# A change to a kernel

A Trainium2 kernel in Tile for eight cores. Each change is traced through the code before it is run; then its result is given, and at the end why.

## The inputs

From the reference program:

~~~python
kernel_name = 'mk_seq_postln_d1_jaxref_r8_d2a7df'
_drawn_inputs = setup_float32
def setup_float32(seed: int=0):
    np.random.seed(seed)
    _w = jnp.asarray
    def _L0_attn_setup():
        import jax, jax.numpy as jnp
        import numpy as np
        B, N, DIM = (2, 256, 128)
        H = 16
        HD = DIM // H
        key = jax.random.key(0)
        ks = jax.random.split(key, 4)
        x = jax.random.normal(ks[0], (B, N, DIM), dtype=jnp.float32)
        w_qkv = jax.random.normal(ks[1], (DIM, 3 * DIM), dtype=jnp.float32) / np.sqrt(DIM)
        w_proj = jax.random.normal(ks[2], (DIM, DIM), dtype=jnp.float32) / np.sqrt(DIM)
        b_proj = jax.random.normal(ks[3], (DIM,), dtype=jnp.float32) * 0.01
        return {'x': x, 'w_qkv': w_qkv, 'w_proj': w_proj, 'b_proj': b_proj}
    _L0_attn_in = _L0_attn_setup()
    def _L0_ffn_setup():
        import jax, jax.numpy as jnp
        import numpy as np
        D_MODEL = 128
        H_SHARED = 256
        H_ROUTED = 128
        N_EXPERTS = 8
        TOP_K = 2
        key = jax.random.key(0)
        ks = jax.random.split(key, 8)
        B, T = (2, 256)
        sc_d = 1.0 / np.sqrt(D_MODEL)
        sc_hs = 1.0 / np.sqrt(H_SHARED)
        sc_hr = 1.0 / np.sqrt(H_ROUTED)
        return {'x': jax.random.normal(ks[0], (B, T, D_MODEL), dtype=jnp.float32), 'router_w': jax.random.normal(ks[1], (N_EXPERTS, D_MODEL), dtype=jnp.float32) * sc_d, 'router_bias': jnp.zeros((N_EXPERTS,), dtype=jnp.float32), 'sw1': jax.random.normal(ks[2], (D_MODEL, H_SHARED), dtype=jnp.float32) * sc_d, 'sw3': jax.random.normal(ks[3], (D_MODEL, H_SHARED), dtype=jnp.float32) * sc_d, 'sw2': jax.random.normal(ks[4], (H_SHARED, D_MODEL), dtype=jnp.float32) * sc_hs, 'ew1': jax.random.normal(ks[5], (N_EXPERTS, D_MODEL, H_ROUTED), dtype=jnp.float32) * sc_d, 'ew2': jax.random.normal(ks[6], (N_EXPERTS, H_ROUTED, D_MODEL), dtype=jnp.float32) * sc_hr}
    _L0_ffn_in = _L0_ffn_setup()
    _d = {'L0_attn_x': _L0_attn_in['x'], 'L0_attn_w_qkv': _L0_attn_in['w_qkv'], 'L0_attn_w_proj': _L0_attn_in['w_proj'], 'L0_attn_b_proj': _L0_attn_in['b_proj'], 'L0_ffn_router_w': _L0_ffn_in['router_w'], 'L0_ffn_router_bias': _L0_ffn_in['router_bias'], 'L0_ffn_sw1': _L0_ffn_in['sw1'], 'L0_ffn_sw3': _L0_ffn_in['sw3'], 'L0_ffn_sw2': _L0_ffn_in['sw2'], 'L0_ffn_ew1': _L0_ffn_in['ew1'], 'L0_ffn_ew2': _L0_ffn_in['ew2']}
    _x0 = _d['L0_attn_x']
    _d['L0_attn_x'] = jax.random.normal(jax.random.fold_in(jax.random.key(0), 1), (8, 1024, 128), dtype=_x0.dtype)
    del _x0
    return _d
def setup_float32(seed=0):
    import zlib
    import numpy as np
    out = dict(_drawn_inputs(seed))
    spreads = {'L0_ffn_router_bias': (0.0, 0.1)}
    factors = {}
    for name, (base, spread) in spreads.items():
        noise = np.random.default_rng([zlib.crc32(name.encode()), seed]).standard_normal(out[name].shape)
        drawn = base * np.exp(spread * noise) if base else spread * noise
        out[name] = jnp.asarray(drawn.astype(out[name].dtype))
    for name, factor in factors.items():
        out[name] = (out[name] * factor).astype(out[name].dtype)
    return out
def setup_inputs():
    return {k: jnp.asarray(v).astype(jnp.bfloat16) for k, v in setup_float32(0).items()}
~~~

## The kernel

This version passes the check below. Lines that stand in the diff are not repeated here, as marked.

~~~python
import concourse.tile as tile
from concourse import bass, mybir
from concourse.masks import make_identity
from concourse.kernels.custom_comms.mesh import tile_mesh_allgather_device
# ... lines 5 to 19 stand in the diff
    nc = tc.nc
    out = outs[0]
# ... lines 22 to 44 stand in the diff
        nc.sync.dma_start(out=sw1[:], in_=ins["L0_ffn_sw1"][:, :])
        sw3 = cp.tile([128, 256], BF, name="sw3")
        nc.sync.dma_start(out=sw3[:], in_=ins["L0_ffn_sw3"][:, :])
        sw2 = cp.tile([128, 2, D], BF, name="sw2")
        nc.sync.dma_start(out=sw2[:], in_=ins["L0_ffn_sw2"].rearrange("(k p) d -> p k d", p=128))
        ew1 = cp.tile([128, E, 128], BF, name="ew1")
        nc.sync.dma_start(out=ew1[:], in_=ins["L0_ffn_ew1"].rearrange("e d h -> d e h"))
        ew2 = cp.tile([128, E, D], BF, name="ew2")
# ... lines 53 to 117 stand in the diff
                nc.vector.scalar_tensor_tensor(out=dst, in0=c[:], scalar=1.5, in1=dst, op0=OP.add, op1=OP.mult)
        def layernorm(dst, y, n):
            st = wp.tile([128, n, 6], F32, name="ln_st")
            mv = wp.tile([128, n, 2], F32, name="ln_mv")
            rs = wp.tile([128, n], F32, name="ln_rs")
            for t in range(n):
                nc.vector.bn_stats(out=st[:, t, :], in_=y[:, t, :])
            for t in range(n):
                nc.vector.bn_aggr(out=mv[:, t, :], in_=st[:, t, :])
            rsqrt(rs[:], mv[:, :, 1], n)
            for t in range(n):
                nc.vector.tensor_scalar(
# ... lines 130 to 312 stand in the diff
~~~

## The check

Each version is built for the chip and then run in the instruction-level simulator with its race detector on. The run must end, and the outputs must be finite and agree with the reference within bounds. A version can fail by a data race, a semaphore race, a deadlock, NaN or inf, wrong values, a read of memory that it has not written, or a refusal by the build. The simulator fills memory that was never written with NaN and refuses most reads of bytes that still belong to an earlier tile. Tile gives a tile its slot at its first write; tiles of one tag take their slots in the order in which the code first writes them, while other ready work may be reordered; a deadlock over slots is found when the kernel is built.

## Change 1, to the kernel above

~~~diff
--- before.py
+++ after.py
@@ -5,15 +5,23 @@
 BF = mybir.dt.bfloat16
 F32 = mybir.dt.float32
 I32 = mybir.dt.int32
+I16 = mybir.dt.int16
 ACTF = mybir.ActivationFunctionType
 OP = mybir.AluOpType
+ET = mybir.EngineType
 NT = 1024
 H = 16
 HD = 8
 D = 128
 E = 8
-SCALE = HD ** -0.5
-UPS = 3
+LOG2E = 1.4426950408889634
+LN2 = 0.6931471805599453
+QS = (HD ** -0.5) * LOG2E * 128.0
+ESC = LN2 / 128.0
+PA = 0.33203125
+PB = 0.66796875
+BLOCKS = [(0, 4), (4, 2), (6, 2)]
+NDVE = [[2, 8, 8, 8], [2, 2, 2, 2], [2, 2, 2, 0]]
 def input_shard_spec():
     return {"L0_attn_x": (("core_a", "core_b", "hbm"), None, None)}
 def kernel(tc, ins, outs):
@@ -22,23 +30,28 @@
     x = ins["L0_attn_x"]
     with (
         tc.sbuf_pool(name="const", bufs=1) as cp,
-        tc.sbuf_pool(name="pp", bufs=4) as pp,
+        tc.sbuf_pool(name="pp", bufs=8) as pp,
+        tc.sbuf_pool(name="dp", bufs=4) as dp,
         tc.sbuf_pool(name="work", bufs=2) as wp,
-        tc.psum_pool(name="ps", bufs=2) as ps,
+        tc.psum_pool(name="psa", bufs=2) as psa,
+        tc.psum_pool(name="psd", bufs=1) as psd,
         tc.psum_pool(name="pav", bufs=1) as pav,
-        tc.psum_pool(name="pm", bufs=1) as pm,
+        tc.psum_pool(name="pm", bufs=2) as pm,
+        tc.tile_pool(name="dr", bufs=2, space=bass.MemoryType.DRAM) as dr,
+        tc.manual_schedule(engines={ET.PE, ET.Activation}),
     ):
         X = cp.tile([128, 8, D], BF, name="X")
-        nc.sync.dma_start(out=X[:, 0:4, :], in_=x[0].rearrange("(p t) c -> p t c", t=8)[:, 0:4, :])
-        nc.scalar.dma_start(out=X[:, 4:8, :], in_=x[0].rearrange("(p t) c -> p t c", t=8)[:, 4:8, :])
+        xr = x[0].rearrange("(p t) c -> p t c", t=8)
         W = cp.tile([128, 384], BF, name="W")
-        nc.sync.dma_start(out=W[:], in_=ins["L0_attn_w_qkv"][:, :])
+        nc.sync.dma_start(out=X[:, 0:4, :], in_=xr[:, 0:4, :])
+        nc.scalar.dma_start(out=W[:], in_=ins["L0_attn_w_qkv"][:, :])
+        nc.sync.dma_start(out=X[:, 4:8, :], in_=xr[:, 4:8, :])
         rw8 = cp.tile([8, 128], BF, name="rw8")
         nc.sync.dma_start(out=rw8[:], in_=ins["L0_ffn_router_w"][:, :])
         rbias = cp.tile([128, 8], BF, name="rbias")
         nc.sync.dma_start(out=rbias[:], in_=ins["L0_ffn_router_bias"][:].unsqueeze(0).to_broadcast([128, 8]))
-        bproj = cp.tile([128, D], BF, name="bproj")
-        nc.sync.dma_start(out=bproj[:], in_=ins["L0_attn_b_proj"][:].unsqueeze(0).to_broadcast([128, D]))
+        bproj = cp.tile([1, D], BF, name="bproj")
+        nc.sync.dma_start(out=bproj[:], in_=ins["L0_attn_b_proj"][:].unsqueeze(0))
         Wp = cp.tile([128, D], BF, name="Wp")
         nc.sync.dma_start(out=Wp[:], in_=ins["L0_attn_w_proj"][:, :])
         sw1 = cp.tile([128, 256], BF, name="sw1")
@@ -53,65 +66,60 @@
         nc.sync.dma_start(out=ew2[:], in_=ins["L0_ffn_ew2"].rearrange("e h d -> h e d"))
         ident = cp.tile([128, 128], BF, name="ident")
         make_identity(nc, ident[:])
+        Wpad = cp.tile([128, 2, H, 32], BF, name="Wpad")
+        nc.vector.memset(Wpad[:], 0.0)
         identf = cp.tile([128, 128], F32, name="identf")
         make_identity(nc, identf[:])
-        Wpad = cp.tile([128, 2, H, 32], BF, name="Wpad")
-        nc.vector.memset(Wpad[:], 0.0)
-        Va = cp.tile([128, 8, H, 9], BF, name="Va")
-        nc.vector.memset(Va[:], 1.0)
+        ones1 = cp.tile([1, 128], BF, name="ones1")
+        nc.vector.memset(ones1[:], 1.0)
         magic = cp.tile([128, 4], I32, name="magic")
         nc.vector.memset(magic[:], 0x5F3759DF)
-        nc.vector.tensor_copy(
-            out=Wpad[:, :, :, 0:8],
-            in_=W[:, 0:256].rearrange("c (q h d) -> c q h d", q=2, h=H),
-        )
+        Va = cp.tile([128, 8, H, 32], BF, name="Va")
+        nc.gpsimd.memset(Va[:], 1.0)
+        VA = cp.tile([128, 8, H, 32], BF, name="VA")
+        VB = cp.tile([128, 8, H, 32], BF, name="VB")
+        nc.gpsimd.memset(VA[:], PA)
+        nc.gpsimd.memset(VB[:], PB)
         xT = cp.tile([128, 8, 128], BF, name="xT")
-        for hf in range(2):
-            xps = ps.tile([128, 4, 128], BF, name="xps", tag="s")
-            for t in range(4):
-                nc.tensor.transpose(xps[:, t, :], X[:, hf * 4 + t, :], ident[:])
-            nc.vector.tensor_copy(out=xT[:, hf * 4:hf * 4 + 4, :], in_=xps[:])
         xTf = xT[:].rearrange("c t p -> c (t p)")
         QT = cp.tile([128, 4, NT], BF, name="QT")
         KT = cp.tile([128, 4, NT], BF, name="KT")
-        def emit_qk(g, qk, half, pool, tag, eng):
-            dst = QT if qk == 0 else KT
+        def xpose(hf, eng):
+            xps = pm.tile([128, 4, 128], BF, name="xps", tag="m")
+            for t in range(4):
+                nc.tensor.transpose(xps[:, t, :], X[:, hf * 4 + t, :], ident[:])
+            if eng == "a":
+                nc.scalar.copy(xT[:, hf * 4:hf * 4 + 4, :], xps[:])
+            else:
+                nc.vector.tensor_copy(out=xT[:, hf * 4:hf * 4 + 4, :], in_=xps[:])
+        def emit_qk(g, qk, half, eng, pool=pm, tag="m"):
             p = pool.tile([128, 512], F32, name="qkps", tag=tag)
             lhs = Wpad[:, qk, 4 * g:4 * g + 4, :].rearrange("c j d -> c (j d)")
             nc.tensor.matmul(p[:], lhsT=lhs, rhs=xTf[:, half * 512:half * 512 + 512], start=True, stop=True)
-            o = dst[:, g, half * 512:half * 512 + 512]
+            o = (QT if qk == 0 else KT)[:, g, half * 512:half * 512 + 512]
+            sc = QS if qk == 0 else 1.0
             if eng == "a":
-                nc.scalar.copy(o, p[:])
+                nc.scalar.activation(out=o, in_=p[:], func=ACTF.Copy, scale=sc)
+            elif qk == 0:
+                nc.vector.tensor_scalar(out=o, in0=p[:], scalar1=sc, scalar2=None, op0=OP.mult)
             else:
                 nc.vector.tensor_copy(out=o, in_=p[:])
-        emit_qk(0, 0, 0, ps, "s", "v")
-        emit_qk(0, 1, 0, ps, "s", "a")
-        emit_qk(0, 1, 1, pav, "av", "v")
-        for hf in range(2):
+        def emit_v(hf):
             vps = pm.tile([128, 4, 128], F32, name="vps", tag="m")
             for t in range(4):
                 nc.tensor.matmul(vps[:, t, :], lhsT=xT[:, hf * 4 + t, :], rhs=W[:, 256:384], start=True, stop=True)
-            nc.vector.tensor_copy(
-                out=Va[:, hf * 4:hf * 4 + 4, :, 0:8],
-                in_=vps[:].rearrange("p t (h d) -> p t h d", h=H),
-            )
-        xb = cp.tile([128, 8, D], F32, name="xb")
-        nc.gpsimd.tensor_add(out=xb[:], in0=X[:], in1=bproj[:].unsqueeze(1).to_broadcast([128, 8, D]))
-        rwT = cp.tile([128, 8], F32, name="rwT")
-        rwp = pm.tile([128, 8], BF, name="rwp", tag="m")
-        nc.tensor.transpose(rwp[:], rw8[:], ident[0:8, 0:8])
-        nc.vector.tensor_copy(out=rwT[:], in_=rwp[:])
-        rbf = cp.tile([128, 8], F32, name="rbf")
-        nc.vector.tensor_copy(out=rbf[:], in_=rbias[:])
+            k = slice(hf * 4, hf * 4 + 4)
+            nc.vector.tensor_copy(out=Va[:, k, :, 0:8], in_=vps[:].rearrange("p t (h d) -> p t h d", h=H))
+            nc.gpsimd.tensor_scalar(out=VA[:, k, :, 0:8], in0=Va[:, k, :, 0:8], scalar1=PA, scalar2=1.0, op0=OP.mult, op1=OP.mult)
+            nc.gpsimd.tensor_scalar(out=VB[:, k, :, 0:8], in0=Va[:, k, :, 0:8], scalar1=PB, scalar2=1.0, op0=OP.mult, op1=OP.mult)
         O = cp.tile([128, 8, H, HD], BF, name="O")
-        EV = cp.tile([128, 8, 8, D], BF, name="EV")
         def rsqrt(dst, var, n):
             a = wp.tile([128, n], F32, name="rs_a")
             nc.vector.tensor_scalar(out=a[:], in0=var, scalar1=1e-5, scalar2=None, op0=OP.add)
             b = wp.tile([128, n], I32, name="rs_b")
             nc.vector.tensor_scalar(out=b[:], in0=a[:].bitcast(I32), scalar1=1, scalar2=None, op0=OP.logical_shift_right)
             nc.vector.tensor_tensor(out=dst.bitcast(I32), in0=magic[:, 0:n], in1=b[:], op=OP.subtract)
-            for _ in range(3):
+            for _ in range(2):
                 c = wp.tile([128, n], F32, name="rs_c")
                 nc.vector.tensor_tensor(out=c[:], in0=dst, in1=dst, op=OP.mult)
                 nc.vector.scalar_tensor_tensor(out=c[:], in0=c[:], scalar=-0.5, in1=a[:], op0=OP.mult, op1=OP.mult)
@@ -130,183 +138,320 @@
                     out=dst[:, t, :], in0=y[:, t, :], scalar1=mv[:, t, 0:1], scalar2=rs[:, t:t + 1],
                     op0=OP.subtract, op1=OP.mult,
                 )
-        def ffn(qb, tail):
-            T = 4
-            tok = slice(qb * T, qb * T + T)
+        def ffn(t0, T, mode):
+            N = T * 128
+            ds = lambda i: bass.ts(i, 128)
+            sx = str(T)
             def bank(shape, dt, name):
-                if tail:
-                    return ps.tile(shape, dt, name=name, tag="s")
                 return pm.tile(shape, dt, name=name, tag="m")
             atp = bank([128, T, 128], BF, "atp")
             for t in range(T):
-                nc.tensor.transpose(atp[:, t, :], O[:, qb * T + t, :, :].rearrange("p h d -> p (h d)"), ident[:])
-            aT = wp.tile([128, T, 128], BF, name="aT")
+                nc.tensor.transpose(atp[:, t, :], O[:, t0 + t, :, :].rearrange("p h d -> p (h d)"), ident[:])
+            aT = wp.tile([128, T, 128], BF, name="aT" + sx)
             nc.vector.tensor_copy(out=aT[:], in_=atp[:])
-            yield
+            yield 2
             yp = bank([128, T, D], F32, "yp")
             for t in range(T):
-                nc.tensor.matmul(yp[:, t, :], lhsT=aT[:, t, :], rhs=Wp[:], start=True, stop=True)
-            y = wp.tile([128, T, D], F32, name="y")
-            nc.vector.tensor_add(out=y[:], in0=yp[:], in1=xb[:, tok, :])
-            yield
-            y1 = wp.tile([128, T, D], F32, name="y1")
-            layernorm(y1, y, T)
-            yield
+                nc.tensor.matmul(yp[:, t, :], lhsT=ident[:], rhs=X[:, t0 + t, :], start=True, stop=False)
+                nc.tensor.matmul(yp[:, t, :], lhsT=ones1[:], rhs=bproj[:], start=False, stop=False)
+                nc.tensor.matmul(yp[:, t, :], lhsT=aT[:, t, :], rhs=Wp[:], start=False, stop=True)
+            y1 = wp.tile([128, T, D], F32, name="y1" + sx, bufs=1)
+            layernorm(y1, yp, T)
+            yield 5
             ytp = bank([128, T, 128], F32, "ytp")
             for t in range(T):
                 nc.tensor.transpose(ytp[:, t, :], y1[:, t, :], identf[:])
-            yT = wp.tile([128, T * 128], BF, name="yT")
-            nc.vector.tensor_copy(out=yT[:], in_=ytp[:].rearrange("d t p -> d (t p)"))
-            yTf = wp.tile([128, T, 128], F32, name="yTf")
-            if tail:
-                nc.scalar.copy(yTf[:], ytp[:])
+            yT = wp.tile([128, N], BF, name="yT" + sx, bufs=1)
+            yTf = wp.tile([128, T, 128], F32, name="yTf" + sx, bufs=1)
+            if mode == "tail":
+                nc.scalar.copy(yT[:], ytp[:].rearrange("d t p -> d (t p)"))
+                nc.vector.tensor_copy(out=yTf[:], in_=ytp[:])
             else:
                 nc.vector.tensor_copy(out=yTf[:], in_=ytp[:])
-            yield
+                nc.gpsimd.tensor_copy(out=yT[:], in_=yTf[:].rearrange("d t p -> d (t p)"))
+            yield 3
             rp = bank([128, T, E], F32, "rp")
             for t in range(T):
                 nc.tensor.matmul(rp[:, t, :], lhsT=yTf[:, t, :], rhs=rwT[:], start=True, stop=True)
-            th = wp.tile([128, T, E], F32, name="th")
+            yield 1
+            th = wp.tile([128, T, E], F32, name="th" + sx)
             nc.scalar.activation(out=th[:], in_=rp[:], func=ACTF.Tanh, scale=0.5)
-            s = wp.tile([128, T, E], F32, name="s")
+            s = wp.tile([128, T, E], F32, name="s" + sx)
             nc.vector.tensor_scalar(out=s[:], in0=th[:], scalar1=0.5, scalar2=0.5, op0=OP.mult, op1=OP.add)
-            sel = wp.tile([128, T, E], F32, name="sel")
+            sel = wp.tile([128, T, E], F32, name="sel" + sx)
             nc.vector.tensor_tensor(out=sel[:], in0=s[:], in1=rbf[:].unsqueeze(1).to_broadcast([128, T, E]), op=OP.add)
-            top = wp.tile([128, T, 8], F32, name="top")
+            top = wp.tile([128, T, 8], F32, name="top" + sx)
             for t in range(T):
                 nc.vector.max(out=top[:, t, :], in_=sel[:, t, :])
             nc.vector.memset(top[:, :, 2:8], -3.0e38)
-            rep = wp.tile([128, T, E], F32, name="rep")
+            rep = wp.tile([128, T, E], F32, name="rep" + sx)
             for t in range(T):
                 nc.vector.match_replace(out=rep[:, t, :], in_to_replace=top[:, t, :], in_values=sel[:, t, :], imm_value=-3.3e38)
-            mask = wp.tile([128, T, E], F32, name="mask")
+            mask = wp.tile([128, T, E], F32, name="mask" + sx)
             nc.vector.tensor_tensor(out=mask[:], in0=rep[:], in1=sel[:], op=OP.not_equal)
-            gs = wp.tile([128, T, E], F32, name="gs")
+            gs = wp.tile([128, T, E], F32, name="gs" + sx)
             nc.vector.tensor_tensor(out=gs[:], in0=mask[:], in1=s[:], op=OP.mult)
-            den = wp.tile([128, T], F32, name="den")
+            den = wp.tile([128, T], F32, name="den" + sx)
             nc.vector.tensor_reduce(out=den[:], in_=gs[:], axis=mybir.AxisListType.X, op=OP.add)
-            ok = wp.tile([128, T], F32, name="ok")
+            ok = wp.tile([128, T], F32, name="ok" + sx)
             nc.vector.tensor_scalar(out=ok[:], in0=den[:], scalar1=1e-9, scalar2=None, op0=OP.is_gt)
-            de = wp.tile([128, T], F32, name="de")
+            de = wp.tile([128, T], F32, name="de" + sx)
             nc.vector.tensor_scalar(out=de[:], in0=den[:], scalar1=1e-9, scalar2=None, op0=OP.add)
-            rc = wp.tile([128, T], F32, name="rc")
+            rc = wp.tile([128, T], F32, name="rc" + sx)
             nc.vector.reciprocal(out=rc[:], in_=de[:])
             nc.vector.tensor_tensor(out=rc[:], in0=rc[:], in1=ok[:], op=OP.mult)
-            hh = wp.tile([128, T], F32, name="hh")
+            hh = wp.tile([128, T], F32, name="hh" + sx)
             nc.vector.tensor_scalar(out=hh[:], in0=ok[:], scalar1=-0.5, scalar2=0.5, op0=OP.mult, op1=OP.add)
-            c1 = wp.tile([128, T, E], F32, name="c1")
+            c1 = wp.tile([128, T, E], F32, name="c1" + sx)
             nc.vector.tensor_tensor(out=c1[:], in0=gs[:], in1=rc[:].unsqueeze(2).to_broadcast([128, T, E]), op=OP.mult)
-            c2 = wp.tile([128, T, E], F32, name="c2")
+            c2 = wp.tile([128, T, E], F32, name="c2" + sx)
             nc.vector.tensor_tensor(out=c2[:], in0=mask[:], in1=hh[:].unsqueeze(2).to_broadcast([128, T, E]), op=OP.mult)
-            comb = wp.tile([128, T, E], BF, name="comb")
+            comb = wp.tile([128, T, E], BF, name="comb" + sx)
             nc.vector.tensor_tensor(out=comb[:], in0=c1[:], in1=c2[:], op=OP.add)
-            yield
-            G = wp.tile([128, E, T * 128], BF, name="G")
-            if tail:
-                for e0 in range(0, E, 3):
-                    n = min(3, E - e0)
-                    hp = ps.tile([128, n, 512], F32, name="hp", tag="s")
-                    for i in range(n):
-                        nc.tensor.matmul(hp[:, i, :], lhsT=ew1[:, e0 + i, :], rhs=yT[:], start=True, stop=True)
-                    nc.scalar.activation(out=G[:, e0:e0 + n, :], in_=hp[:], func=ACTF.Gelu)
+            SH = wp.tile([128, 2, N], BF, name="SH" + sx, bufs=1)
+            def shared(k):
+                ap_ = bank([128, N], F32, "ap_")
+                nc.tensor.matmul(ap_[:], lhsT=sw1[:, k * 128:k * 128 + 128], rhs=yT[:], start=True, stop=True)
+                bp = bank([128, N], F32, "bp")
+                nc.tensor.matmul(bp[:], lhsT=sw3[:, k * 128:k * 128 + 128], rhs=yT[:], start=True, stop=True)
+                yield 1
+                ta = wp.tile([128, N], F32, name="ta" + sx, bufs=1)
+                nc.scalar.activation(out=ta[:], in_=ap_[:], func=ACTF.Tanh, scale=0.5)
+                u = wp.tile([128, N], F32, name="u" + sx, bufs=1)
+                nc.vector.scalar_tensor_tensor(out=u[:], in0=ta[:], scalar=1.0, in1=ap_[:], op0=OP.add, op1=OP.mult)
+                nc.vector.scalar_tensor_tensor(out=SH[:, k, :], in0=u[:], scalar=0.5, in1=bp[:], op0=OP.mult, op1=OP.mult)
+                yield 3
+            G = wp.tile([128, E, N], BF, name="G" + sx, bufs=1)
+            GC = wp.tile([128, E, N], BF, name="GC" + sx, bufs=1)
+            per = 1024 // N
+            def gelu_mm(e0):
+                hp = psa.tile([128, per, N], F32, name="hp" + sx, tag="s")
+                for i in range(per):
+                    nc.tensor.matmul(hp[:, i, :], lhsT=ew1[:, e0 + i, :], rhs=yT[:], start=True, stop=True)
+                return hp
+            def gelu_act(e0, hp):
+                nc.scalar.activation(out=G[:, e0:e0 + per, :], in_=hp[:], func=ACTF.Gelu)
+            def gelus():
+                for e0 in range(0, E, per):
+                    gelu_act(e0, gelu_mm(e0))
+            if mode == "tail":
+                yield 0
+                gelus()
+            for k in range(2):
+                yield from shared(k)
+            if mode == "tail":
+                for e in range(E):
+                    cb = bank([128, T, 128], F32, "cb")
+                    for t in range(T):
+                        nc.tensor.matmul(cb[:, t, :], lhsT=comb[:, t, e:e + 1].to_broadcast([128, 128]), rhs=ident[:], start=True, stop=True)
+                    nc.vector.tensor_tensor(out=GC[:, e, :], in0=G[:, e, :], in1=cb[:].rearrange("m t p -> m (t p)"), op=OP.mult)
             else:
-                hS = wp.tile([128, E, T * 128], BF, name="hS", bufs=1)
+                ctp = bank([T * E, 128], BF, "ctp")
+                nc.tensor.transpose(ctp[:], comb[:].rearrange("p t e -> p (t e)"), ident[:])
+                cts = wp.tile([T * E, 128], BF, name="cts" + sx)
+                nc.vector.tensor_copy(out=cts[:], in_=ctp[:])
+                cbd = dr.tile([T * E, 128], BF, name="cbd" + sx)
+                nc.sync.dma_start(out=cbd[:], in_=cts[:])
+                cbs = wp.tile([128, T, E, 128], BF, name="cbs" + sx, bufs=1)
+                nc.sync.dma_start(out=cbs[:].rearrange("q t e p -> q (t e) p"), in_=cbd[:].unsqueeze(0).to_broadcast([128, T * E, 128]))
+                if mode == "late":
+                    yield "late"
+                else:
+                    yield 6
+                if mode == "late":
+                    gelus()
+                else:
+                    for e0 in range(0, E, per):
+                        inject.append((lambda e0=e0: gelu_mm(e0), lambda hp, e0=e0: gelu_act(e0, hp)))
+                    yield 6
                 for e in range(E):
-                    hp = bank([128, 512], F32, "hp")
-                    nc.tensor.matmul(hp[:], lhsT=ew1[:, e, :], rhs=yT[:], start=True, stop=True)
-                    nc.vector.tensor_copy(out=hS[:, e, :], in_=hp[:])
-                    yield
-            SH = wp.tile([128, 2, T * 128], BF, name="SH")
-            for k in range(2):
-                ap_ = bank([128, 512], F32, "ap_")
-                nc.tensor.matmul(ap_[:], lhsT=sw1[:, k * 128:k * 128 + 128], rhs=yT[:], start=True, stop=True)
-                ta = wp.tile([128, 512], F32, name="ta")
-                nc.scalar.activation(out=ta[:], in_=ap_[:], func=ACTF.Tanh, scale=0.5)
-                u = wp.tile([128, 512], F32, name="u")
-                nc.vector.scalar_tensor_tensor(out=u[:], in0=ta[:], scalar=1.0, in1=ap_[:], op0=OP.add, op1=OP.mult)
-                yield
-                bp = bank([128, 512], F32, "bp")
-                nc.tensor.matmul(bp[:], lhsT=sw3[:, k * 128:k * 128 + 128], rhs=yT[:], start=True, stop=True)
-                nc.vector.scalar_tensor_tensor(out=SH[:, k, :], in0=u[:], scalar=0.5, in1=bp[:], op0=OP.mult, op1=OP.mult)
-                yield
-            if not tail:
-                nc.scalar.activation(out=G[:], in_=hS[:], func=ACTF.Gelu)
-            GC = wp.tile([128, E, T * 128], BF, name="GC")
-            for e in range(E):
-                cb = bank([128, T, 128], F32, "cb")
-                for t in range(T):
-                    nc.tensor.matmul(cb[:, t, :], lhsT=comb[:, t, e:e + 1].to_broadcast([128, 128]), rhs=ident[:], start=True, stop=True)
-                nc.vector.tensor_tensor(out=GC[:, e, :], in0=G[:, e, :], in1=cb[:].rearrange("m t p -> m (t p)"), op=OP.mult)
-                yield
-            op_ = (pav.tile([128, T, D], F32, name="op_", tag="av") if tail else bank([128, T, D], F32, "op_"))
-            for t in range(T):
+                    eng = nc.gpsimd if e % 3 == 2 else nc.vector
+                    eng.tensor_tensor(out=GC[:, e, :].rearrange("h (t p) -> h t p", t=T), in0=G[:, e, :].rearrange("h (t p) -> h t p", t=T), in1=cbs[:, :, e, :], op=OP.mult)
+                yield 6
+            op_ = bank([128, T, D], F32, "op_")
+            for t in range(T):
+                nc.tensor.matmul(op_[:, t, :], lhsT=yT[:, ds(t)], rhs=ident[:], start=True, stop=False)
                 for k in range(2):
-                    nc.tensor.matmul(op_[:, t, :], lhsT=SH[:, k, t * 128:t * 128 + 128], rhs=sw2[:, k, :], start=(k == 0), stop=False)
+                    nc.tensor.matmul(op_[:, t, :], lhsT=SH[:, k, ds(t)], rhs=sw2[:, k, :], start=False, stop=False)
                 for e in range(E):
-                    nc.tensor.matmul(op_[:, t, :], lhsT=GC[:, e, t * 128:t * 128 + 128], rhs=ew2[:, e, :], start=False, stop=(e == E - 1))
-            z = wp.tile([128, T, D], F32, name="z")
-            nc.vector.tensor_add(out=z[:], in0=op_[:], in1=y1[:])
-            yield
-            zo = wp.tile([128, T, D], BF, name="zo")
-            layernorm(zo, z, T)
-            ev = wp.tile([128, 8, T * D], BF, name="ev")
+                    nc.tensor.matmul(op_[:, t, :], lhsT=GC[:, e, ds(t)], rhs=ew2[:, e, :], start=False, stop=(e == E - 1))
+            zo = wp.tile([128, T, D], BF, name="zo" + sx)
+            layernorm(zo, op_, T)
+            ev = wp.tile([128, 8, T * D], BF, name="ev" + sx, bufs=1)
             tile_mesh_allgather_device(
                 tc, ev[:], zo[:].rearrange("p t c -> p (t c)"), "R p f -> S p R f", replica_groups=[list(range(8))])
             nc.sync.dma_start(
-                out=out.rearrange("r (p t) c -> p r t c", t=8)[:, :, tok, :],
+                out=out.rearrange("r (p t) c -> p r t c", t=8)[:, :, t0:t0 + T, :],
                 in_=ev[:].rearrange("p r (t c) -> p r t c", t=T))
-            yield
-        units = [(qb, g, kt, j) for qb in range(2) for g in range(4) for kt in range(8) for j in range(4)]
-        steps = [units[i:i + UPS] for i in range(0, len(units), UPS)]
+            yield 0
+        steps = []
+        for b, (t0, T) in enumerate(BLOCKS):
+            r = 4 // T
+            for g in range(4):
+                slots = [(b, g, kg, j) for kg in range(8 // r) for j in range(4)]
+                nd = NDVE[b][g]
+                lim = len(slots) - 4
+                dv = set()
+                for i in range(nd):
+                    dv.add(int((i + 0.5) * lim / nd))
+                acts = [s for i, s in enumerate(slots) if i not in dv]
+                dves = [(i, s) for i, s in enumerate(slots) if i in dv]
+                assert len(acts) % 2 == 0
+                for i in range(0, len(acts), 2):
+                    pos = slots.index(acts[i + 1])
+                    dd = []
+                    while dves and dves[0][0] <= pos:
+                        dd.append(dves.pop(0)[1])
+                    steps.append(dict(b=b, g=g, acts=acts[i:i + 2], dves=dd, last=(i + 2 >= len(acts))))
+                assert not dves
+        NS = len(steps)
         S = {}
+        def score(dst, slot):
+            b, g, kg, j = slot
+            t0, T = BLOCKS[b]
+            r, w = 4 // T, T * 128
+            R = slice(32 * j, 32 * j + 32)
+            for kk in range(r):
+                kt = kg * r + kk
+                nc.tensor.matmul(
+                    dst[:, kk * w:kk * w + w], lhsT=KT[R, g, kt * 128:kt * 128 + 128],
+                    rhs=QT[R, g, t0 * 128:t0 * 128 + w], start=True, stop=True)
         def scores(i):
+            t = psa.tile([128, 2, 512], F32, name="sc", tag="s")
+            for u, slot in enumerate(steps[i]["acts"]):
+                score(t[:, u, :], slot)
+            S[i] = t
+            SD[i] = []
+            for slot in steps[i]["dves"]:
+                td = psd.tile([128, 512], F32, name="sd", tag="d")
+                score(td[:], slot)
+                SD[i].append(td)
+        SD = {}
+        avt = {}
+        cnt = {}
+        def av(slot, rhs_list):
+            b, g, kg, j = slot
+            t0, T = BLOCKS[b]
+            r, w = 4 // T, T * 128
+            if (b, g) not in avt:
+                avt[(b, g)] = pav.tile([128, 512], F32, name="avt", tag="av")
+            A = avt[(b, g)]
+            h = 4 * g + j
+            for kk in range(r):
+                kt = kg * r + kk
+                c = cnt.get((b, g, j), 0)
+                cnt[(b, g, j)] = c + 1
+                for n, (V, P) in enumerate(rhs_list):
+                    nc.tensor.matmul(
+                        A[32 * j:32 * j + 32, 0:w], lhsT=V[:, kt, h, :], rhs=P[:, kk * w:kk * w + w],
+                        start=(c == 0 and n == 0), stop=(c == 7 and n == len(rhs_list) - 1),
+                        tile_position=(0, 32 * j))
+        def finish_group(b, g):
+            t0, T = BLOCKS[b]
+            w = T * 128
+            A = avt.pop((b, g))
+            As = wp.tile([128, 512], BF, name="As")
+            nc.vector.tensor_copy(out=As[:, 0:w], in_=A[:, 0:w])
+            return As
+        def finish_group2(b, g, As):
+            t0, T = BLOCKS[b]
+            tp = pm.tile([128, T, 4, 32], BF, name="tp", tag="m")
+            for t in range(T):
+                nc.tensor.transpose(tp[:, t, :, :].rearrange("p j d -> p (j d)"), As[:, t * 128:t * 128 + 128], ident[:])
+            rec = wp.tile([128, T, 4, 1], F32, name="rec" + str(T))
+            nc.vector.reciprocal(out=rec[:], in_=tp[:, :, :, 8:9])
+            nc.vector.tensor_tensor(
+                out=O[:, t0:t0 + T, 4 * g:4 * g + 4, :], in0=tp[:, :, :, 0:8],
+                in1=rec[:].to_broadcast([128, T, 4, 8]), op=OP.mult)
+        inject = []
+        inflight = []
+        nxt = [0]
+        def prefetch():
+            if inject:
+                mm, act = inject.pop(0)
+                inflight.append((None, act, mm()))
+            elif nxt[0] < NS:
+                scores(nxt[0])
+                inflight.append((nxt[0], None, None))
+                nxt[0] += 1
+        xpose(0, "v")
+        nc.vector.tensor_copy(
+            out=Wpad[:, :, :, 0:8],
+            in_=W[:, 0:256].rearrange("c (q h d) -> c q h d", q=2, h=H),
+        )
+        emit_qk(0, 0, 0, "v", psd, "d")
+        emit_qk(0, 1, 0, "a", pav, "av")
+        prefetch()
+        prefetch()
+        xpose(1, "v")
+        emit_v(0)
+        emit_qk(0, 1, 1, "v")
+        pend = [lambda: emit_v(1)]
+        for g in range(1, 4):
+            for a in ((0, 0), (1, 0), (1, 1)):
+                pend.append(lambda g=g, a=a: emit_qk(g, a[0], a[1], "v"))
+        for g in range(4):
+            pend.append(lambda g=g: emit_qk(g, 0, 1, "v"))
+        rwT = cp.tile([128, 8], F32, name="rwT")
+        rbf = cp.tile([128, 8], F32, name="rbf")
+        def misc_setup():
+            rwp = pm.tile([128, 8], BF, name="rwp", tag="m")
+            nc.tensor.transpose(rwp[:], rw8[:], ident[0:8, 0:8])
+            nc.vector.tensor_copy(out=rwT[:], in_=rwp[:])
+            nc.vector.tensor_copy(out=rbf[:], in_=rbias[:])
+        pend.append(misc_setup)
+        avq = []
+        gens = []
+        wait = 0
+        fin = []
+        for i in range(NS):
             st = steps[i]
-            t = ps.tile([128, UPS, 512], F32, name="sc", tag="s")
-            for u, (qb, g, kt, j) in enumerate(st):
-                nc.tensor.matmul(
-                    t[:, u, :], lhsT=KT[32 * j:32 * j + 32, g, kt * 128:kt * 128 + 128],
-                    rhs=QT[32 * j:32 * j + 32, g, qb * 512:qb * 512 + 512], start=True, stop=True)
-            S[i] = t
-        avt = [None]
-        def av(i, P):
-            for u, (qb, g, kt, j) in enumerate(steps[i]):
-                h = 4 * g + j
-                if kt == 0 and j == 0:
-                    avt[0] = pav.tile([128, 4, 4, 9], F32, name="avt", tag="av")
-                A = avt[0]
-                for qt in range(4):
-                    nc.tensor.matmul(
-                        A[:, qt, j, :], lhsT=P[:, u, qt * 128:qt * 128 + 128], rhs=Va[:, kt, h, :],
-                        start=(kt == 0 and j == 0 and qt == 0), stop=(kt == 7), skip_group_check=True)
-                if kt == 7 and j == 3:
-                    rec = wp.tile([128, 4, 4, 1], F32, name="rec")
-                    nc.vector.reciprocal(out=rec[:], in_=A[:, :, :, 8:9])
-                    nc.vector.tensor_tensor(
-                        out=O[:, qb * 4:qb * 4 + 4, 4 * g:4 * g + 4, :], in0=A[:, :, :, 0:8],
-                        in1=rec[:].to_broadcast([128, 4, 4, 8]), op=OP.mult)
-        pend = []
-        for g in range(1, 4):
-            pend += [(g, 0, 0), (g, 1, 0), (g, 1, 1)]
-        pend += [(g, 0, 1) for g in range(4)]
-        gen = None
-        scores(0)
-        scores(1)
-        for i in range(len(steps)):
-            st = steps[i]
-            n = len(st)
-            P = pp.tile([128, UPS, 512], BF, name="P")
-            nc.scalar.activation(out=P[:, 0:n, :], in_=S.pop(i)[:, 0:n, :], func=ACTF.Exp, scale=SCALE)
-            if i + 2 < len(steps):
-                scores(i + 2)
+            while inflight[0][0] is None:
+                _, act, hp = inflight.pop(0)
+                act(hp)
+                prefetch()
+            inflight.pop(0)
+            P = pp.tile([128, 2, 512], BF, name="P")
+            nc.scalar.activation(out=P[:], in_=S.pop(i)[:], func=ACTF.Exp, scale=ESC)
+            for u, slot in enumerate(st["acts"]):
+                avq.append((i + 1, slot, [(Va, P[:, u, :])]))
+            for slot, td in zip(st["dves"], SD.pop(i)):
+                ib = dp.tile([128, 512], I16, name="ib")
+                nc.vector.tensor_scalar(out=ib[:], in0=td[:], scalar1=16256.0, scalar2=0.0, op0=OP.add, op1=OP.max)
+                mb = dp.tile([128, 512], I16, name="mb")
+                nc.vector.tensor_scalar(out=mb[:], in0=ib[:], scalar1=0x7F, scalar2=0x3F80, op0=OP.bitwise_and, op1=OP.bitwise_or)
+                eb = dp.tile([128, 512], I16, name="eb")
+                nc.vector.tensor_scalar(out=eb[:], in0=ib[:], scalar1=0x7F80, scalar2=None, op0=OP.bitwise_and)
+                em = dp.tile([128, 512], BF, name="em")
+                nc.vector.tensor_tensor(out=em[:], in0=ib[:].bitcast(BF), in1=mb[:].bitcast(BF), op=OP.mult)
+                avq.append((i + 4, slot, [(VA, em), (VB, eb[:].bitcast(BF))]))
+            prefetch()
             if pend:
-                g, qk, hf = pend.pop(0)
-                emit_qk(g, qk, hf, pm, "m", "v")
-            elif gen is not None:
-                next(gen, None)
-            av(i, P)
-            if gen is None and st[-1][0] == 1:
-                gen = ffn(0, False)
-        for _ in gen:
+                pend.pop(0)()
+            if st["last"] or i % 2 == 1:
+                flush = st["last"]
+                rest = []
+                for item in avq:
+                    if flush or item[0] <= i + 1:
+                        av(item[1], item[2])
+                    else:
+                        rest.append(item)
+                avq[:] = rest
+            if st["last"]:
+                fin.append((i + 2, st["b"], st["g"], finish_group(st["b"], st["g"])))
+            while fin and (fin[0][0] <= i or i == NS - 1):
+                _, b, g, As = fin.pop(0)
+                finish_group2(b, g, As)
+                if g == 3 and b < 2:
+                    gens.append([i + 3, ffn(BLOCKS[b][0], BLOCKS[b][1], "mid" if b == 0 else "late")])
+            if gens and gens[0][0] != "late" and gens[0][0] <= i:
+                n = next(gens[0][1], None)
+                if n is None:
+                    gens.pop(0)
+                else:
+                    gens[0][0] = n if n == "late" else i + n
+        for _, gen in gens:
+            for _ in gen:
+                pass
+        for _ in ffn(BLOCKS[2][0], BLOCKS[2][1], "tail"):
             pass
-        for _ in ffn(1, True):
-            pass
~~~

### Trace

1. Hunks in order.
 - Constants: I16, QS, ESC, PA, PB, BLOCKS, NDVE.
 - Pools: `pp` 8, `dp` 4, PSUM pools `psa` 2, `psd` 1, `pav` 1, `pm` 2, a DRAM pool `dr`, and `manual_schedule` for PE and Activation.
 - Setup: bproj becomes [1,128]; Va, VA, VB are 32 wide; xb and EV go.
 - `rsqrt`: 2 Newton trips.
 - `ffn(t0, T, mode)`: residuals move to PE, gates take a DRAM bounce, `ev` gets bufs=1.
 - Attention: some exps move to the Vector engine, AV is transposed with four column tiles, and a new driver loop runs it all.

2. PSUM space. `sc` is [128,2,512] F32, two banks, times 2 = 4; `hp` is 1024 F32, also two banks. `psd` 1, `pav` 1, `pm` 2. The total is 8, exactly the memory. Every "m" tile is at most 2 KiB (`ytp` is 4*128*4 = 2048). SBUF: const near 56 KiB, `pp` 16, `dp` 16, work roughly 75. That is far from the limit.

3. Step table. Block 0: 32 slots per group. nd=2 leaves 30 acts, 15 steps; nd=8 leaves 24, 12 steps. Thus 15+36 = 51. Block 1: 16 slots, nd=2, 7 steps, 28 in all. Block 2: 7+7+7+8 = 29. NS = 108, and every act count is even. For nd=8, lim=28, the DVE slots are 1,5,8,12,15,19,22,26, in local steps 0,2,3,4,5,7,8,9, one per step. The last is before the final act, so `assert not dves` holds.

4. Is `td` with one slot a cycle? `scores(i+1)` is emitted before the `ib` of step i. PE at td(i+1) waits for `ib`(i), whose inputs are td(i), already issued, and a `dp` slot. The slots of `em` and `eb` are freed by AV on PE. Group 1 starts at i=15, so flushes fall on even local steps: item 0 at 4, 2 and 3 at 6, 4 and 5 at 8, 7 at 10, 8 and 9 at 11. The em of local 5 takes the slot of local 0 (freed at 4); 7 takes that of 2 (6); 8 that of 3 (6); 9 that of 4 (8). Each freeing AV precedes its user. Group 0's parity is looser, with two items. The four slots suffice, and PE's fixed order does not wait on itself.

5. P has 8 slots and each P is consumed within about two steps. `As` has two slots and its transposes come two steps later, while groups last at least 7 steps. `avt` has one slot: the next group's first AV waits for the `As` copy, which needs only the flushed AVs.

6. The "m" tag across yields. `shared` writes `ap_` and `bp`, yields, and only then emits `ta`, `u` and `SH`. Between them a `tp` transpose may queue on PE and wait for `ap_`. On Activation, `ta` sits behind exp(i+1) alone, whose scores were issued two steps earlier; `u` and `SH` need no later PE work. PE is released. The same holds for `rp` before `th`.

7. Inject. The mid ffn: block 0 ends at i=50, finish_group2 runs at 52, and the generator starts at 55. Yields 2,5,3,1,1,3,1,3,6 put `inject.append` at i=80. At 81 prefetch issues mm0, at 82 mm1; at 83 the while loop emits act0, mm2, act1, mm3, act2, scores(83), act3, scores(84). Then `inflight[0][0]` is 83, as popped. G is complete before GC at 86. The generator finishes at 93. Late starts at 94 and would reach "late" at 113, past NS; the drain loop `for _ in gen` completes it. No G is left unwritten.

8. Readiness. KT half 1 of group 0 is emitted before the loop; the first scores use only kt 0 and 1. `emit_v(1)` runs at i=0 before AV of kt 4. Group 1's Q and K arrive at i=1..3, while its scores come at i=13. QT half 1 is done by 13, and `rwT` by 14, long before the ffn at 55. The pads of VA and VB are memset whole, so column 8 carries PA and PB.

9. AV accumulation. Four groups are open at once in one bank, each with `start` at its own c==0. The Trainium skill's PSUM page makes the zero region bank by 32-partition quadrant, and each `A[32*j:32*j+32, 0:w]` is exactly one quadrant with M=32. One start cannot clear another. c runs 0..7, and a last DVE entry stops on its second matmul. Column tiles with all 128 rows are not different row tiles. Within one `sc` tile, scores of different row tiles go to different banks: `t[:, u, :]` is 2 KiB.

10. Fast exp arithmetic. td is 128*log2 of the weight; +16256 gives bf16 bits. With mantissa m, em = 2^e(1+m)^2 and eb = 2^e. PA*em+PB*eb at m=0 is 1.0, at 0.5 is 1.415, near 1 is 1.996. This tracks 2^(e+m) closely. Scores are of order 1, so int16 does not overflow. Exact integer masks suit the Vector engine's bit mode; td is its only PSUM input. The Activation path uses ESC*QS = HD^-0.5, the original scale.

11. Operands. GpSimd touches Va, yTf, G and cbs, all SBUF. `finish_group2`, `u` and `SH` each take one PSUM tensor. Transposes keep their dtype (As and comb BF, y1 F32 with identf). `yp` and `op_` start each t after the previous t finished, so a cleared bit costs nothing. `cbs[:, :, e, :]` is indexed (t,p), matching the (t e) row order of `cts`. The cbd DRAM tile orders its write and read.

12. Values. Adding X and bproj in PE accumulates in fp32. The second residual uses bf16 yT, an error below 0.01 for |y| under 4. Two Newton trips leave about 5e-6. Router ties may flip a token, though yTf stays fp32.

13. `ev` with `bufs=1`: late and tail share one slot "ev2". Peers write it remotely in the tail's all-gather. Could they overwrite before this core's output DMA has read? The helper's body is not printed. Locally the tail's destination is a new tile whose first access waits for the late read; a peer is held only if the helper signals readiness from that access. This stays an open risk.

14. Weighing: no certain fault was found. The riskiest new accesses are the reused `ev` and the single-slot td. For td, the `ib` line frees the bank before the next score; for `ev`, only the release of its tile speaks for it. The forecast is a pass, with a race on `ev` or a scheduling deadlock as the main alternatives.

Verdict before the run: it passes the check (chance of passing: 72 in 100).

### Result

The version passed the check.

## Why change 1 passed

A near version deadlocked:

~~~text
concourse.bass_interp.DeadlockException: Deadlock detected!
Tile hp4_1601 (needed by I-1602, InstMatmult from kernel.py::231) is waiting for a slot of tag 's' of pool 'psa' (bufs=2); all of that tag's slots are held by sc_1570, sc_1590.
If the tiles on a line above must be live at the same time, raise bufs= for their tag or give some of them another tag.
Core 0, ins I-1603, InstMatmult from kernel.py::231 deadlocked waiting for instruction I-1602, InstMatmult from kernel.py::231 to start in instruction I-1603
Core 0, ins I-1604, InstActivation from kernel.py::232 deadlocked waiting for instruction I-1603, InstMatmult from kernel.py::231 to complete in instruction I-1604
[cut]
~~~

From that version to this one:

~~~diff
--- before.py
+++ after.py
@@ -225,10 +225,14 @@
             GC = wp.tile([128, E, N], BF, name="GC" + sx, bufs=1)
             per = 1024 // N
+            def gelu_mm(e0):
+                hp = psa.tile([128, per, N], F32, name="hp" + sx, tag="s")
+                for i in range(per):
+                    nc.tensor.matmul(hp[:, i, :], lhsT=ew1[:, e0 + i, :], rhs=yT[:], start=True, stop=True)
+                return hp
+            def gelu_act(e0, hp):
+                nc.scalar.activation(out=G[:, e0:e0 + per, :], in_=hp[:], func=ACTF.Gelu)
             def gelus():
                 for e0 in range(0, E, per):
-                    hp = psa.tile([128, per, N], F32, name="hp" + sx, tag="s")
-                    for i in range(per):
-                        nc.tensor.matmul(hp[:, i, :], lhsT=ew1[:, e0 + i, :], rhs=yT[:], start=True, stop=True)
-                    nc.scalar.activation(out=G[:, e0:e0 + per, :], in_=hp[:], func=ACTF.Gelu)
+                    gelu_act(e0, gelu_mm(e0))
             if mode == "tail":
                 yield 0
@@ -255,5 +259,10 @@
                 else:
                     yield 6
-                gelus()
+                if mode == "late":
+                    gelus()
+                else:
+                    for e0 in range(0, E, per):
+                        inject.append((lambda e0=e0: gelu_mm(e0), lambda hp, e0=e0: gelu_act(e0, hp)))
+                    yield 6
                 for e in range(E):
                     eng = nc.gpsimd if e % 3 == 2 else nc.vector
@@ -355,4 +364,15 @@
                 out=O[:, t0:t0 + T, 4 * g:4 * g + 4, :], in0=tp[:, :, :, 0:8],
                 in1=rec[:].to_broadcast([128, T, 4, 8]), op=OP.mult)
+        inject = []
+        inflight = []
+        nxt = [0]
+        def prefetch():
+            if inject:
+                mm, act = inject.pop(0)
+                inflight.append((None, act, mm()))
+            elif nxt[0] < NS:
+                scores(nxt[0])
+                inflight.append((nxt[0], None, None))
+                nxt[0] += 1
         xpose(0, "v")
         nc.vector.tensor_copy(
@@ -362,6 +382,6 @@
         emit_qk(0, 0, 0, "v", psd, "d")
         emit_qk(0, 1, 0, "a", pav, "av")
-        scores(0)
-        scores(1)
+        prefetch()
+        prefetch()
         xpose(1, "v")
         emit_v(0)
@@ -387,4 +407,9 @@
         for i in range(NS):
             st = steps[i]
+            while inflight[0][0] is None:
+                _, act, hp = inflight.pop(0)
+                act(hp)
+                prefetch()
+            inflight.pop(0)
             P = pp.tile([128, 2, 512], BF, name="P")
             nc.scalar.activation(out=P[:], in_=S.pop(i)[:], func=ACTF.Exp, scale=ESC)
@@ -401,6 +426,5 @@
                 nc.vector.tensor_tensor(out=em[:], in0=ib[:].bitcast(BF), in1=mb[:].bitcast(BF), op=OP.mult)
                 avq.append((i + 4, slot, [(VA, em), (VB, eb[:].bitcast(BF))]))
-            if i + 2 < NS:
-                scores(i + 2)
+            prefetch()
             if pend:
                 pend.pop(0)()
~~~

Most exposed was `psa`: tag "s" has two slots, shared by `sc` and `hp`, while `manual_schedule` covers PE and Activation.

In the near version the mid ffn called `gelus()` inside step 80, after `scores(i + 2)`. Both slots then held score tiles for steps 81 and 82. PE met the `hp` matmul, which needs a slot; Activation met the Gelu ahead of the exps that would free one. The message names this: `hp4_1601` waits for tag 's', held by `sc_1570` and `sc_1590`, and the Activation I-1604 waits for the matmul. The suffix 4 means T = 4, so it is the mid block. The rule, from the message and the code: under a fixed order, a tile's slot must be freed by an instruction not placed behind that tile's own user.

Here `inject` only queues the work. After the two initial calls, each `prefetch()` runs after a consumer has been emitted (an exp, or `act(hp)`) and emits at most one producer, a step's scores or one Gelu's matmuls, so `inflight` never exceeds two. At step 81 `hp` takes the slot that exp 81 frees. At 83 the `while inflight[0][0] is None` loop emits each Gelu before the next producer. The late and tail `gelus()` run after the loop, with no score tile live.

The trace in hindsight. Step 7 decided it: its order (mm0 at 81, mm1 at 82, act0 before mm2 at 83, scores 83 and 84 last) recounts correctly. It used that order to show G complete, and never counted the two `psa` slots; step 14 ranked `ev` and td above them.

Step 8 miscounts in "the first scores use only kt 0 and 1": the two initial `prefetch()` calls take slots 0 to 3, all kg = 0, so only kt 0. The conclusion stands.

Step 13 rested on the unprinted all-gather body. The simulator pass shows no race on `ev` there; on a chip it is not run. The pass also settles the slot deadlock and the router flips as far as the check looks.

To carry over. When a side job is threaded into a software pipeline whose PE and Activation orders are fixed, count the live tiles of every shared PSUM tag at the point of emission, and check that the instruction releasing the new tile's slot neither stands behind the new tile's own writer or consumer in one of those fixed orders nor waits for work that does.
